# A change to a kernel

A Trainium2 kernel in raw Bass. Each change is traced through the code before it is run; then its result is given, and at the end why.

## The inputs

From the reference program:

~~~python
kernel_name = 'mk_seq_preln_d1_jaxref_r4_5c19c4'
~~~

The reference program's inputs, by name, type and shape:

~~~text
L0_attn_x: float32 [16, 512, 512]
L0_attn_Wq: float32 [256, 512]
L0_attn_Wk: float32 [256, 512]
L0_attn_Wv: float32 [512, 512]
L0_attn_Wog: float32 [512, 512]
L0_attn_Wig: float32 [8, 512]
L0_attn_big: float32 [8]
L0_attn_Wfg: float32 [8, 512]
L0_attn_bfg: float32 [8]
L0_attn_gamma: float32 [8, 64]
L0_attn_Wout: float32 [512, 512]
L0_ffn_w1: float32 [2048, 512]
L0_ffn_b1: float32 [2048]
L0_ffn_w2: float32 [512, 2048]
L0_ffn_b2: float32 [512]
~~~

## The kernel

This version passes the check below. Parts that the changes do not touch are left out, as marked.

~~~python
from contextlib import ExitStack
import concourse.bass as bass
from concourse import mybir
F32 = mybir.dt.float32
F16 = mybir.dt.float16
I32 = mybir.dt.int32
ALU = mybir.AluOpType
ACT = mybir.ActivationFunctionType
AX = mybir.AxisListType
P = 128
# ... lines 11 to 17 stand in the diff
TINY = 2.0 ** -100
HI, LO = 0, 1
def at(b, per, k):
    return b * per + k
class Chain:
    def __init__(self, b, per):
        self.b, self.per, self.n = b, per, 0
    def next(self):
        self.n += 1
        assert self.n <= self.per, self.n
        return at(self.b, self.per, self.n)
DVE_L, DVE_A = 3, 6 + 2 + 4 * 5 + 4 + 2
POOL_A = 4
def block_program(nc, x, Wq, Wk, Wv, Wog, Wig, big, Wfg, bfg, gamma, Wout, w1, b1, w2, b2, out):
    B, S, D = x.shape
    QK, DV_ALL = Wq.shape[0], Wv.shape[0]
    NH, DHV = gamma.shape
    DQ = QK // NH
    FF = w1.shape[0]
    T = S // P
    KD = D // P
    NF = FF // P
    HG = NH * DQ // P
    H4 = NH // HG
    VA = DHV + 1
    GATE_F = 32
    GROWS = GATE_F + NH
    ROW_C, ROW_EM, ROW_G = range(3)
    STACK = 2 * 32 + NH
    UNITS = FF * D // (P * D)
    LATE = S - P
    G_V, G_QK, G_O, G_OUT = range(4)
    C_V, C_QK, C_O, C_OUT = (g * D for g in range(4))
    W_GATE, W_V, W_QK, W_O, W_OUT, W_GELU, GAMMA = range(7)
    EARLY, LATER = slice(W_GATE, W_QK), slice(W_QK, GAMMA)
    assert (T, KD, HG, QK, DV_ALL) == (4, 4, 2, 256, D)
    U_GATE, U_V, U_K, U_Q, U_O, U_S = 0, 1, 2, 4, 6, 10
    U_Y = U_S + NH // 2
    X_PAIRS = (U_Y, U_Y)
    PA_USES = U_Y + T
    PS_USES = (1 + HG, 2 + HG)
    F_V, F_KEYS, F_SCORES = range(3)
    PS_FILLS = F_SCORES + HG
    U_F1, U_F2 = 0, NF
    U_T2 = -KD
    PF_USES = NF + T
    U_V2, U_GT, U_U = 0, 2, 3
    U_H = U_U + T - 1
    PH_USES = U_H + T
    gate_r = nc.dram_tensor("gate_r", (B, NH, S), F32, kind="Internal").ap()
    gate_w = nc.dram_tensor("gate_w", (B, NH, LATE), F32, kind="Internal").ap()
    with ExitStack() as ctx:
        def sb(name, shape, dt=F32):
            return ctx.enter_context(nc.sbuf_tensor(name, shape, dt))
        def pb(name):
            return ctx.enter_context(nc.psum_tensor(name, [P, 2, 512], F32))
        def sem(name):
            return ctx.enter_context(nc.semaphore(name))
        wT = sb("wT", [P, 2, KD, 4 * D], F16)
        wgT = sb("wgT", [P, KD, 2, P // 2], F16)
        w1T = sb("w1T", [P, KD, FF], F16)
        w2T = sb("w2T", [P, NF, D], F16)
        b1c = sb("b1c", [P, NF])
        b2r = sb("b2r", [P, D])
# ... lines 82 to 88 stand in the diff
        bound = sb("bound", [P, 7])
        floor2 = sb("floor2", [P, 6])
        wscale = sb("wscale", [P, 6])
        winv = sb("winv", [P, 6])
        gcol = sb("gcol", [P, KD])
        split_scale = sb("split_scale", [P, 2])
        evac = sb("evac", [P, 6])
        asum1, asum2 = sb("asum1", [P, UNITS // 2]), sb("asum2", [P, KD])
        w12 = sb("w12", [P, 4, 2])
        xin = sb("xin", [P, T, D])
        xres = sb("xres", [P, T, D])
        x1b = sb("x1b", [P, T, D])
        xT = sb("xT", [P, 2, T, KD, P], F16)
        hoT = sb("hoT", [P, T, 2, KD, P], F16)
        x2T = sb("x2T", [P, 2, T, KD, P], F16)
        qT = sb("qT", [P, HG, S])
        kT = sb("kT", [P, HG, S])
        qw = sb("qw", [P, HG, LATE])
        fcol = sb("fcol", [P, HG, T - 1])
        vaug = sb("vaug", [P, T, NH, VA])
        sig = sb("sig", [P, T, D])
        dec = sb("dec", [P, NH, S])
        ktok = sb("ktok", [P, T - 1, QK])
        cst = sb("cst", [P, T - 1, HG, VA])
        g32 = sb("g32", [P, 2, S])
        gT = sb("gT", [P, 2, NF, S], F16)
        stack = sb("stack", [STACK, S])
        gtok = sb("gtok", [P, T, 3, NH])
        stats = sb("stats", [P, T, 6])
        mean, dif, dev, ve, rstd = (sb(n, [P, T]) for n in ("mean", "dif", "dev", "ve", "rstd"))
        den, hsum, hvar, hinv = (sb(n, [P, NH]) for n in ("den", "hsum", "hvar", "hinv"))
        asums, thr, nthr = (w12[:, i, :] for i in (0, 2, 3))
        scratch = cst[:, :, :, :].rearrange("p c g n -> p (c g n)")
        ones, peaks, peak_col = scratch[:, 0:P], scratch[:, P:P + 7], scratch[:, P + 8:P + 9]
        PEAK_COLS = (EARLY, slice(LATER.start, LATER.stop + 1))
        gu, gl = g32[0:NH, 0, :], g32[0:NH, 1, :]
# ... lines 125 to 135 left out
        psh = ctx.enter_context(nc.psum_tensor("psh", [P, H4, 512], F32))
# ... lines 137 to 144 left out
        s_pchain = sem("s_pchain")
# ... lines 146 to 172 left out
        r_loaded = [sem(f"r_loaded{g}") for g in range(HG)]
# ... lines 174 to 176 left out
        pa_free = [sem("pa_free0"), sem("pa_free1")]
        pf_free = [sem("pf_free0"), sem("pf_free1")]
        ps_free = [sem("ps_free0"), sem("ps_free1")]
# ... lines 180 to 191 left out
        masked = sem("masked")
# ... lines 193 to 214 left out
        def pa_done(b, use):
            return pa_taken(b, use) + 1
        def x_index(b, k):
            return k if b == 0 else KD + X_PAIRS[k // 2] + k
        def ps_done(b, n):
            return at(b, PS_USES[n % 2], PS_USES[n % 2] - HG + n // H4 + 1)
        def in_ps(n):
            return n % H4 < 2
        def score_use(n):
            return U_S + 2 * (n // H4) + n % 2
        def score_bank(n):
            return ps[:, n % 2, :] if in_ps(n) else pa[:, score_use(n) % 2, :]
# ... lines 227 to 243 left out
        def per_head(ap, n):
            return ap.rearrange("p (a h) -> p a h", h=H4).unsqueeze(3).to_broadcast([P, HG, H4, n])
        by_bank = psh[:, :, 0:HG * VA].rearrange("p h (a v) -> p a h v", v=VA)
        heads, norms = by_bank[:, :, :, 0:DHV], by_bank[:, :, :, DHV]
        def by_head(ap):
            return ap.rearrange("p (a h v) -> p a h v", a=HG, h=H4)
# ... lines 250 to 261 left out
        def early_w2(n):
            return (dec[:, 0:T, :], dec[:, T:2 * T, :], xres[:, :, :],
# ... lines 264 to 275 left out
        def _(sp):
            sp.dma_start(xin[:, :, :], x[0].rearrange("(t p) d -> p t d", p=P)).then_inc(x_loaded, 16)
            for g, parts in enumerate(((Wv,), (Wq, Wk), (Wog,), (Wout,))):
# ... lines 279 to 283 left out
                if g == G_V:
# ... lines 285 to 287 left out
                    sp.dma_start(gate_bias[0:NH, :], big.unsqueeze(1)).then_inc(s_bias, 16)
                    sp.dma_start(gate_bias[GATE_F:GROWS, :], bfg.unsqueeze(1)).then_inc(s_bias, 16)
# ... lines 290 to 298 left out
            def residual(b, tiles):
                if isinstance(b, int) and b == 0:
                    sp.wait_ge(ps_fill, PS_FILLS)
                    sp.wait_ge(pa_fill, pa_filled(b, score_use(NH - 1)))
# ... lines 303 to 306 left out
            def gate_rows(b):
# ... lines 308 to 314 left out
                for g in range(HG):
                    sp.dma_start(dec[:, g * H4:(g + 1) * H4, :],
                                 gate_r[b, g * H4:(g + 1) * H4, :].rearrange("h s -> (h s)").partition_broadcast(P)
                                 .rearrange("p (h s) -> p h s", s=S)).then_inc(r_loaded[g], 16)
                sp.wait_ge(w_stored, at(b, 16, 16))
                for h in range(H4):
                    for g in range(HG):
                        sp.dma_start(qw[h * DQ:(h + 1) * DQ, g, :],
                                     gate_w[b, g * H4 + h, :].partition_broadcast(DQ)).then_inc(w_loaded, 16)
# ... lines 324 to 344 left out
            def heads_out(b, fb, transposed=None, load=None):
                for j in range(T):
# ... lines 347 to 352 left out
                    if j == T - 1:
                        residual(b, RES_TILES[2])
                    elif fb is not None:
                        store(fb, j, wait=False)
                    sp.dma_start(hoT[:, j, :, :, :].rearrange("p a k c -> p (a k) c"),
                                 head_parts[j % 2].rearrange("p a d -> p (a d)"),
                                 transpose=True).then_inc(hoT_loaded[j], 16)
                if fb is not None:
                    store(fb, T - 1)
            sp.wait_ge(pa_fill, x_index(0, KD - 1) + 1)
            load_x(1)
            gate_rows(0)
            for n in range(4):
                sp.wait_ge(s_tern, 4 * (n + 1))
                sp.dma_start(rows[:, 4 * n:4 * n + 4, :],
                             w2.rearrange("(n p) (c d) -> p n c d", p=P, d=D)[:, n, :, :]).then_inc(s_w12[1][n], 16)
            residual(0, RES_TILES[0])
            residual(0, RES_TILES[1])
            heads_out(0, None, lambda: sp.wait_ge(pa_fill, x_index(1, KD - 1) + 1), lambda: load_x(2))
            for b in range(1, B - 1):
                gate_rows(b)
                transpose_x2(b - 1)
                transpose_x(b + 1)
                heads_out(b, b - 1)
            gate_rows(B - 1)
            transpose_x2(B - 2)
            residual(B - 1, RES_TILES[1])
            heads_out(B - 1, B - 2)
            for t in range(T):
                store(B - 1, t)
            for t in range(T):
                sp.wait_ge(out_stored[t], 16 * B)
        @block.gpsimd
        def _(pool):
            nc.gpsimd.memset(gate_bias[:, :], 0.0)
            nc.gpsimd.memset(peak[:, :], 0.0)
# ... lines 389 to 395 stand in the diff
            nc.gpsimd.memset(half[:, :], -0.5)
# ... lines 397 to 405 stand in the diff
                pool.wait_ge(var1, at(b, 1, 1))
                nc.gpsimd.tensor_tensor(rstd[:, :], ve[:, :], half[:, 0:T], ALU.pow).then_inc(rstd1_ok, 1)
            def ternary_low():
                for u in range(0, UNITS, 2):
                    if u == 0:
                        pool.wait_ge(s_thr, 1)
# ... lines 412 to 425 stand in the diff
                pool.wait_ge(pa_free[U_Q % 2], pa_done(b, U_Q))
                nc.gpsimd.tensor_tensor(qw[:, :, :], qw[:, :, :], qT[:, :, P:S], ALU.mult).then_inc(qw_ok, 1)
            def head_norm(b, j):
                pool.wait_ge(hvar_ok, at(b, T, j + 1))
                nc.gpsimd.tensor_tensor(hinv[:, :], hvar[:, :], half[:, :], ALU.pow).then_inc(pool_a, 1)
                pool.wait_ge(pool_a, at(b, POOL_A, j + 1))
                hc = by_head(cent[j % 2])
                nc.gpsimd.tensor_tensor(hc, hc, per_head(hinv[:, :], DHV), ALU.mult).then_inc(hn_ok, 1)
            def gated_lo(b, j):
                pool.wait_ge(ho_hi, at(b, T, j + 1))
                nc.gpsimd.tensor_tensor(head_parts[j % 2][:, LO, :], cent[j % 2], head_parts[j % 2][:, HI, :],
                                        ALU.subtract).then_inc(ho_lo[j], 1)
            def residual_bias(b, t):
                use = U_Y + t
                pool.wait_ge(pa_free[use % 2], pa_done(b, use))
                if not (isinstance(b, int) and b == 0):
                    pool.wait_ge(out_stored[t], at(b, 16, 0))
                nc.gpsimd.tensor_tensor(x1b[:, t, :], xres[:, t, :], b2r[:, :], ALU.add).then_inc(x1b_ok, 1)
            def layer_norm2(b):
                pool.wait_ge(var2, at(b, 1, 1))
                nc.gpsimd.tensor_tensor(rstd[:, :], ve[:, :], half[:, 0:T], ALU.pow).then_inc(rstd2_ok, 1)
            layer_norm(0)
            def bounds(cols, step):
                n = cols.stop - cols.start
                pool.wait_ge(s_bound, step)
                nc.gpsimd.tensor_tensor(floor2[:, cols], bound[:, cols], half[:, 0:n], ALU.pow).then_inc(s_rbound, 1)
            bounds(EARLY, 1)
            bounds(LATER, 2)
            def sequence(b, ahead):
# ... lines 455 to 464 stand in the diff
                    head_norm(b, j)
                gated_lo(b, T - 1)
                for t in range(T):
                    if t == 1 and b + 2 < B:
                        layer_norm(b + 2)
                    residual_bias(b, t)
                layer_norm2(b)
            sequence(0, True)
            for b in range(1, B - 1):
                sequence(b, True)
            sequence(B - 1, False)
        @block.scalar
        def _(act):
            def sum_squares(g):
                if g == G_V:
                    act.wait_ge(s_const, 1)
                elif g is None:
                    act.wait_ge(s_sums, 1)
                else:
                    act.wait_ge(s_sums, 2)
                if g is None:
                    act.wait_ge(s_wload[4], 32)
                    nc.scalar.activation(sig[0:GROWS, 0, :], th, ACT.Square,
                                         accum_out=peak[0:GROWS, W_GATE:W_GATE + 1]).then_inc(s_sums, 1)
                else:
                    act.wait_ge(s_wload[g], 32 if g == G_QK else 16)
                    nc.scalar.activation(sig[:, :, :], group_rows(g), ACT.Square,
                                         accum_out=peak[:, W_V + g:W_V + g + 1]).then_inc(s_sums, 1)
            def weights_hi(*uses):
                for n in uses:
                    g, k = weight_use(n)
                    act.wait_ge(s_wfill, n + 1)
                    if n in (USES_V[0], USES_QK[0]):
                        act.wait_ge(s_scales, 1 if n == USES_V[0] else 2)
                    if g is None:
                        nc.scalar.activation(wgT[:, :, HI, 0:GROWS], wbank[w_bank(n)][:, 0:KD * GROWS].rearrange("p (k r) -> p k r", r=GROWS),
# ... lines 501 to 560 left out
            def gates(b, fb):
# ... lines 562 to 570 left out
                act.wait_ge(pa_free[U_GATE % 2], pa_done(b, U_GATE))
# ... lines 572 to 595 left out
            def value(b, t):
                if t == 0:
                    act.wait_ge(pa_fill, pa_filled(b, U_V))
                    bank, free = pa[:, U_V % 2, :], pa_free[U_V % 2]
                elif t == 1:
                    act.wait_ge(ps_fill, at(b, PS_FILLS, F_V + 1))
                    bank, free = ps[:, 1, :], ps_free[1]
                else:
                    act.wait_ge(ph_fill, at(b, PH_USES, U_V2 + t - 1))
                    bank, free = ph[:, t - 2, :], ph_free
                nc.scalar.activation(vaug[:, t, :, 0:DHV], bank.rearrange("p (h v) -> p h v", v=DHV),
                                     ACT.Copy, scale=evac[:, W_V:W_V + 1]).then_inc(free, 1)
            def output_gate(b, *ns):
                for n in ns:
                    use = U_O + n
                    act.wait_ge(pa_fill, pa_filled(b, use))
                    nc.scalar.activation(sig[:, n, :], pa[:, use % 2, :], ACT.Copy,
                                         scale=evac[:, W_O:W_O + 1]).then_inc(pa_free[use % 2], 1)
            def sigmoids(b):
                for n in (U_O + 2, U_O + 3):
                    act.wait_ge(pa_free[n % 2], pa_done(b, n))
                nc.scalar.activation(sig[:, :, :], sig[:, :, :], ACT.Sigmoid).then_inc(sig_ok, 1)
            def gate_columns(b):
                act.wait_ge(ph_fill, at(b, PH_USES, U_GT + 1))
                nc.scalar.activation(gtok[:, :, :, :], ph[:, 0, :].rearrange("p (t a h) -> p t a h", t=T, h=32)[:, :, 0:3, 0:NH],
                                     ACT.Copy).then_inc(ph_free, 1)
            def keys(b, *ns):
                for n in ns:
                    use = U_K + n
                    act.wait_ge(pa_fill, pa_filled(b, use))
                    nc.scalar.activation(kT[:, n, :], pa[:, use % 2, :], ACT.Copy,
                                         scale=evac[:, W_QK:W_QK + 1]).then_inc(pa_free[use % 2], 1)
            def queries(b, *ns):
                if 0 in ns:
                    act.wait_ge(r_stored, at(b, 16, 16))
                    act.wait_ge(w_stored, at(b, 16, 16))
                for n in ns:
                    use = U_Q + n
                    act.wait_ge(pa_fill, pa_filled(b, use))
# ... lines 635 to 641 stand in the diff
                    for j in range(T):
                        last = nc.scalar.activation(dec[:, h, tok(j)], dec[:, h, tok(j)], ACT.Exp,
                                                    bias=gtok[:, j, ROW_C, h:h + 1])
                    last.then_inc(d_ok, 1)
            def split2_hi(fb, ks):
                for k in ks:
                    act.wait_ge(pf_fill, pf_filled(fb, U_T2 + k))
                    nc.scalar.activation(x2T[:, HI, :, k, :], by_tile(pf[:, (U_T2 + k) % 2, :]), ACT.Copy,
                                         scale=X_SCALE).then_inc(x2t_hi, 1)
            def gelu(fb, f):
                use = U_F1 + f
                act.wait_ge(pf_fill, pf_filled(fb, use))
                if f >= 2:
                    act.wait_ge(gs_ok, at(fb, NF, f - 1))
                if f == 0:
                    act.wait_ge(gate_act, at(fb, 5, 5))
                nc.scalar.activation(g32[:, f % 2, :], pf[:, use % 2, :], ACT.Gelu, bias=b1c[:, f:f + 1],
                                     scale=1.0 / X_SCALE).then_inc(pf_free[use % 2], 1)
                act.wait_ge(pf_free[use % 2], pf_done(fb, use))
                nc.scalar.activation(gT[:, HI, f, :], g32[:, f % 2, :], ACT.Copy,
                                     scale=wscale[:, W_GELU:W_GELU + 1]).then_inc(g_hi, 1)
            def squares(b, j):
                act.wait_ge(ph_free, at(b, PH_USES, U_H + j + 1))
                nc.scalar.activation(square, cent[j % 2].rearrange("p (a s) -> p a s", a=2), ACT.Square).then_inc(sq_ok, 1)
            def gated_hi(b, j):
                act.wait_ge(gated_ok, at(b, T, j + 1))
                if j >= 2:
                    act.wait_ge(hoT_loaded[j - 2], at(b, 16, 16))
                nc.scalar.activation(head_parts[j % 2][:, HI, :], cent[j % 2], ACT.Copy).then_inc(ho_hi, 1)
            def sequence(b, fb, ahead):
                run_f = fb is not None
                if run_f and ahead:
                    tokens_hi(b + 1)
                gates(b, fb)
                if run_f:
                    keys(b, 1)
# ... lines 678 to 696 left out
                decay(b, 0)
                output_gate(b, 0)
                decay(b, 2)
                output_gate(b, 1)
                decay(b, 4)
                decay(b, 6)
# ... lines 703 to 757 left out
        def _(dve):
# ... lines 759 to 772 left out
            def bounds(cols, step):
# ... lines 774 to 782 left out
                else:
                    setup_step(nc.vector.tensor_copy(bound[:, known], peak_all[:, 0:n]))
                    gelu, wout, gmax = (bound[:, c:c + 1] for c in (W_GELU, W_OUT, GAMMA))
                    setup_step(nc.vector.tensor_scalar(gelu, gelu, float(D), None, ALU.add))
# ... lines 787 to 825 left out
            def thresholds():
                dve.wait_ge(s_abs, 4 + UNITS // 2)
                nc.vector.tensor_reduce(asums[:, 0:1], asum1[:, :], AX.X, ALU.add)
                nc.vector.tensor_reduce(asums[:, 1:2], asum2[:, :], AX.X, ALU.add).then_inc(s_asum, 1)
# ... lines 830 to 833 left out
            def ternary(*units):
                for u in units:
# ... lines 836 to 843 left out
                    nc.vector.scalar_tensor_tensor(tern(u), rows[:, u, :], thr[:, 0:1], low(u), ALU.is_ge,
                                                   ALU.subtract).then_inc(s_tern, 1)
            def ternary2(q):
# ... lines 847 to 854 left out
                nc.vector.scalar_tensor_tensor(tern(u), rows[:, u, :], thr[:, 1:2], low(u), ALU.is_ge,
                                               ALU.subtract).then_inc(s_tern2, 1)
            def mean_var(stats, order, ch):
                nc.vector.tensor_tensor(mean[:, :], stats[:, :, 1], stats[:, :, 4], ALU.add)
                nc.vector.tensor_tensor(dif[:, :], stats[:, :, 1], stats[:, :, 4], ALU.subtract)
                nc.vector.tensor_tensor(dev[:, :], stats[:, :, 2], stats[:, :, 5], ALU.add).then_inc(order, 1)
# ... lines 861 to 863 left out
                nc.vector.tensor_scalar(dev[:, :], dev[:, :], 1.0 / D, LN_EPS, ALU.mult, ALU.add).then_inc(order, 1)
                dve.wait_ge(order, ch.next())
            def norm_stats(b, *tiles):
                xstats = stats if b < 2 else ahead_stats
                for t in tiles:
# ... lines 869 to 871 left out
                    if t == T - 1:
# ... lines 873 to 876 left out
                        nc.vector.tensor_tensor(ve[:, :], dif[:, :], dev[:, :], ALU.add).then_inc(var1, 1)
# ... lines 878 to 882 left out
            def split_lo(b, ks):
                for k in ks:
                    n = x_index(b, k)
                    dve.wait_ge(x_hi, b * KD + k + 1)
                    nc.vector.scalar_tensor_tensor(xT[:, LO, :, k, :], by_tile(pa[:, n % 2, :]), X_SCALE, xT[:, HI, :, k, :],
                                                   ALU.mult, ALU.subtract).then_inc(pa_free[n % 2], 1)
# ... lines 889 to 896 left out
            def gate_decay(b, ch, between):
                dve.wait_ge(gate_lo, at(b, 1, 1))
                nc.vector.tensor_tensor(th, pa[0:GROWS, U_GATE % 2, :], th, ALU.add).then_inc(pa_free[U_GATE % 2], 1)
# ... lines 900 to 907 left out
                nc.vector.tensor_scalar(gu, ge, 1.0, None, ALU.add).then_inc(gate_dve, 1)
# ... lines 909 to 911 left out
                nc.vector.tensor_tensor(gf, gf, ge, ALU.add).then_inc(dve_a, 1)
# ... lines 913 to 916 left out
                nc.vector.tensor_tensor_scan(gu, gf, gi, 0.0, ALU.add, ALU.max).then_inc(gate_dve, 1)
                for j in range(T):
                    last = nc.vector.tensor_tensor_scan(gl[:, tok(j)], one[0:NH, :].to_broadcast([NH, P]), gf[:, tok(j)], 0.0,
                                                        ALU.mult, ALU.add)
# ... lines 921 to 927 left out
                nc.vector.tensor_tensor(ge[:, 0:LATE].rearrange("h (c s) -> h c s", s=P),
                                        th[0:NH, P:S].rearrange("h (c s) -> h c s", s=P),
                                        gu[:, P - 1:LATE:P].unsqueeze(2).to_broadcast(list(chunks)), ALU.add)
                nc.vector.tensor_tensor(gf[:, 0:LATE].rearrange("h (c s) -> h c s", s=P),
                                        stack[0:NH, 0:LATE].rearrange("h (c s) -> h c s", s=P),
                                        th[0:NH, P - 1:LATE:P].unsqueeze(2).to_broadcast(list(chunks)),
                                        ALU.add).then_inc(gate_dve, 1)
                between[1]()
            def split_parts(b, ch, use, whole, halves):
                for n in range(HG):
                    dve.wait_ge(pa_free[(use + n) % 2], pa_done(b, use + n))
# ... lines 939 to 942 left out
            def weigh_keys(b, chunks, src, free):
                n = len(chunks)
                nc.vector.tensor_tensor(ktok[:, chunks[0]:chunks[0] + n, :].rearrange("p c (h d) -> p c h d", d=DQ),
                                        src.rearrange("p (c h d) -> p c h d", c=n, d=DQ),
                                        gtok[:, chunks[0]:chunks[0] + n, ROW_G, :].unsqueeze(3).to_broadcast([P, n, NH, DQ]),
                                        ALU.mult).then_inc(free, 1)
            def keys_first(b):
                dve.wait_ge(ph_free, at(b, PH_USES, U_GT + 1))
                dve.wait_ge(ps_fill, at(b, PS_FILLS, F_KEYS + 1))
                weigh_keys(b, (0, 1), ps[:, 0, :], ps_free[0])
            def keys_last(b):
                dve.wait_ge(ps_fill, at(b, PS_FILLS, F_KEYS + 1))
                weigh_keys(b, (2,), ps[:, 1, 0:QK], ps_free[1])
# ... lines 956 to 958 left out
            def state(b, j):
# ... lines 960 to 966 left out
                for g in range(HG):
                    last = nc.vector.scalar_tensor_tensor(cst[:, j, g, :], cst[:, j - 1, g, :], fcol[:, g, j - 1:j],
                                                          ph[:, g, 0:VA], ALU.mult, ALU.add)
                last.then_inc(ph_free, 1)
            def weigh(b, n):
                if in_ps(n):
                    dve.wait_ge(ps_fill, at(b, PS_FILLS, F_SCORES + n // H4 + 1))
                else:
                    dve.wait_ge(pa_fill, pa_filled(b, score_use(n)))
                dve.wait_ge(d_ok, at(b, NH, n + 1))
                nc.vector.scalar_tensor_tensor(dec[:, n, :], score_bank(n), split_scale[:, 1:2], dec[:, n, :],
                                               ALU.mult, ALU.mult).then_inc((ps_free if in_ps(n) else pa_free)[n % 2], 1)
            def head_stats(b, j, ch):
# ... lines 980 to 984 left out
                den_of = den[:, :].rearrange("p (a h) -> p a h", h=H4)
                nc.vector.tensor_tensor(den_of, norms, gtok[:, j, ROW_EM, :].rearrange("p (a h) -> p a h", h=H4), ALU.max)
                nc.vector.tensor_reduce(hsum[:, :].rearrange("p (a h) -> p a h", h=H4), heads, AX.X,
                                        ALU.add).then_inc(dve_a, 1)
# ... lines 989 to 992 left out
                nc.vector.tensor_scalar(den[:, :], den[:, :], MLSTM_EPS, None, ALU.add).then_inc(dve_a, 1)
# ... lines 994 to 1001 left out
                nc.vector.tensor_reduce(hsum[:, :], square.rearrange("p a (h v) -> p (a h) v", v=DHV), AX.X,
                                        ALU.add).then_inc(dve_a, 1)
# ... lines 1004 to 1006 left out
                nc.vector.scalar_tensor_tensor(hvar[:, :], hsum[:, :], 1.0 / DHV, den[:, :], ALU.mult,
                                               ALU.add).then_inc(hvar_ok, 1)
# ... lines 1009 to 1015 left out
            def residual(b, t, ch):
# ... lines 1017 to 1022 left out
                nc.vector.scalar_tensor_tensor(xres[:, t, :], pa[:, use % 2, :], evac[:, W_OUT:W_OUT + 1], xres[:, t, :],
                                               ALU.mult, ALU.add).then_inc(pa_free[use % 2], 1)
                dve.wait_ge(pa_free[use % 2], pa_done(b, use))
                nc.vector.bn_stats(stats[:, t, :], xres[:, t, :]).then_inc(dve_a, 1)
                dve.wait_ge(dve_a, ch.next())
                if t == T - 1:
                    mean_var(stats, dve_a, ch)
                    nc.vector.tensor_tensor(ve[:, :], dif[:, :], dev[:, :], ALU.add).then_inc(var2, 1)
# ... lines 1031 to 1048 left out
            def result(fb, t):
# ... lines 1050 to 1052 left out
                nc.vector.scalar_tensor_tensor(x1b[:, t, :], pf[:, use % 2, :], winv[:, W_GELU:W_GELU + 1], x1b[:, t, :],
                                               ALU.mult, ALU.add).then_inc(pf_free[use % 2], 1)
            def sequence(b, fb, ahead):
# ... lines 1056 to 1076 left out
                def hidden(*fs):
                    if run_f:
                        for f in fs:
                            gelu_lo(fb, f, b if ahead else None)
                if run_f:
                    if ahead:
# ... lines 1083 to 1169 left out
        def _(pe):
            PARTS = ((HI, HI), (HI, LO), (LO, HI))
            def weights(*uses):
                for n in uses:
# ... lines 1174 to 1179 left out
                    elif k == 0:
# ... lines 1181 to 1223 left out
            def take_pa(b, use):
                count = pa_taken(b, use)
                if not (isinstance(count, int) and count == 0):
                    pe.wait_ge(pa_free[use % 2], count)
# ... lines 1228 to 1234 left out
            def transposes(b, ks):
                for k in ks:
                    n = x_index(b, k)
                    bank = pa[:, n % 2, :]
                    if n >= 2:
                        pe.wait_ge(pa_free[n % 2], n // 2)
# ... lines 1241 to 1245 left out
            def x_ready(b):
                if isinstance(b, int) and b <= 1:
                    for n in (x_index(b, KD - 2), x_index(b, KD - 1)):
                        pe.wait_ge(pa_free[n % 2], n // 2 + 1)
                else:
                    pe.wait_ge(xT_loaded, at(b, 16, -16))
# ... lines 1252 to 1267 left out
            def late_values(b, t):
                if not (isinstance(b, int) and b == 0):
                    pe.wait_ge(ph_free, at(b, PH_USES, 0))
                if t == 1:
                    if not (isinstance(b, int) and b == 0):
                        pe.wait_ge(ps_free[1], at(b, PS_USES[1], 0))
                    bank, fill = ps[:, 1, :], ps_fill
                else:
                    bank, fill = ph[:, t - 2, :], ph_fill
                token_products(bank, xT[:, :, t, :, :], C_V).then_inc(fill, 1)
# ... lines 1278 to 1294 left out
            def key_tokens_all(b):
                for n in range(HG):
                    pe.wait_ge(pa_free[(U_K + n) % 2], pa_done(b, U_K + n))
                if not (isinstance(b, int) and b == 0):
                    pe.wait_ge(ps_free[0], at(b, PS_USES[0], 0))
                    pe.wait_ge(ph_free, at(b, PH_USES, 0))
                pe.wait_ge(ps_free[1], at(b, PS_USES[1], 1))
                key_tokens(0, ps[:, 0, 0:QK])
                key_tokens(1, ps[:, 0, QK:2 * QK])
                key_tokens(2, ps[:, 1, 0:QK]).then_inc(ps_fill, 1)
            def outer(b, j):
                take_ph(b, U_U + j)
                if j == 2:
                    pe.wait_ge(ps_free[1], at(b, PS_USES[1], 2))
                if j == 0:
                    pe.wait_ge(ps_free[0], at(b, PS_USES[0], 1))
                    pe.wait_ge(pa_free[U_V % 2], pa_done(b, U_V))
                    pe.wait_ge(ps_free[1], at(b, PS_USES[1], 1))
                    pe.wait_ge(ph_free, at(b, PH_USES, U_V2 + 2))
                for g in range(HG):
                    for h in range(H4):
                        own = slice(h * DQ, (h + 1) * DQ)
                        last = nc.tensor.matmul(ph[own, g, 0:VA], ktok[:, j, g * P + h * DQ:g * P + (h + 1) * DQ],
                                                vaug[:, j, g * H4 + h, :], start=True, stop=True)
                last.then_inc(ph_fill, 1)
            def scores(b, g):
                heads_of = range(g * H4, (g + 1) * H4)
                for n in heads_of:
                    if not in_ps(n):
                        take_pa(b, score_use(n))
                    else:
                        pe.wait_ge(ps_free[n % 2], ps_done(b, n) - 1)
                if g == 0:
                    pe.wait_ge(kq_split, at(b, 2, 2))
                for j in range(T):
                    for i, (ks, qs) in enumerate(PARTS):
                        for h, n in enumerate(heads_of):
                            rows_of = slice(h * DQ, (h + 1) * DQ)
                            last = nc.tensor.matmul(score_bank(n)[:, tok(j)], k_halves[rows_of, ks, g, tok(j)],
                                                    q_halves[rows_of, qs, g, tok(j)], start=(i == 0), stop=(i == 2))
                            if j == T - 1 and i == 2 and h > 0:
                                last.then_inc(ps_fill if in_ps(n) else pa_fill, 1)
# ... lines 1337 to 1346 stand in the diff
                    for g in range(HG):
                        for h in range(H4):
                            own = slice(h * DQ, (h + 1) * DQ)
                            nc.tensor.matmul(psh[:, h, g * VA:(g + 1) * VA], qw[own, g, tok(j - 1)], cst[own, j - 1, g, :],
                                             start=(g == 0), stop=False, skip_group_check=True)
            def chunk_head(b, j, h):
                g, i = divmod(h, H4)
                last = nc.tensor.matmul(psh[:, i, g * VA:(g + 1) * VA], dec[:, h, tok(j)], vaug[:, j, h, :],
                                        start=(j == 0 and g == 0), stop=(g == HG - 1), skip_group_check=True)
                if h == NH - 1:
                    last.then_inc(ph_fill, 1)
            def project(b, t):
                pe.wait_ge(hoT_loaded[t], at(b, 16, 16))
                tokens(b, U_Y + t, hoT[:, t, :, :, :], C_OUT)
            def transposes2(fb, ks):
                for k in ks:
                    bank = take_pf(fb, U_T2 + k)
                    for t in range(T):
                        if k == 0:
                            pe.wait_ge(xn2_ok, at(fb, T, t + 1))
                        last = nc.tensor.transpose(bank[:, tok(t)], xres[:, t, tok(k)], ident[:, :])
                    last.then_inc(pf_fill, 1)
            def up(fb, f):
                bank = take_pf(fb, U_F1 + f)
                for k in range(KD):
                    if f == 0 and isinstance(fb, int) and fb == B - 1:
                        pe.wait_ge(pf_free[(U_T2 + k) % 2], pf_done(fb, U_T2 + k))
                    elif f == 0 and k == 0:
                        pe.wait_ge(x2T_loaded, at(fb, 16, 16))
                    for part in (HI, LO):
                        last = nc.tensor.matmul(bank, w1T[:, k, tok(f)], x2T[:, part, :, k, :],
                                                start=(k == 0 and part == HI), stop=(k == KD - 1 and part == LO))
                last.then_inc(pf_fill, 1)
            def down(fb, t, fs, b=None, j=None):
                bank = take_pf(fb, U_F2 + t) if fs[0] == 0 else pf[:, (U_F2 + t) % 2, :]
                if j is not None:
                    chunk_state(b, j)
                for f in fs:
                    if t == 0 and (f % 4 == 0 or f >= NF - 4):
                        pe.wait_ge(gs_ok, at(fb, NF, max(f + 1, min(f + 4, NF - 4))))
                    for part in (HI, LO):
                        last = nc.tensor.matmul(bank, gT[:, part, f, tok(t)], w2T[:, f, :],
                                                start=(f == 0 and part == HI), stop=(f == NF - 1 and part == LO),
                                                skip_group_check=True)
                        if f == NF - 1 and part == LO:
                            last.then_inc(pf_fill, 1)
                        if j is not None:
                            chunk_head(b, j, 2 * (f - fs[0]) + part)
            QUARTERS = [range(NF // 4 * i, NF // 4 * (i + 1)) for i in range(4)]
            def sequence(b, fb, ahead):
                def hidden(*fs):
                    if fb is not None:
                        for f in fs:
                            up(fb, f)
                def model(t, *quarters):
                    if fb is not None:
                        for q in quarters:
                            down(fb, t, QUARTERS[q])
                def chunk(j, t, q):
                    if fb is not None:
                        down(fb, t, QUARTERS[q], b, j)
                    else:
                        chunk_state(b, j)
                        for h in range(NH):
                            chunk_head(b, j, h)
                first = fb is None
                def prepare(*uses):
                    if first:
                        weights(*uses)
                if first:
                    weights_ready(USE_GATE)
                gates(b)
                prepare(*USES_QK[0:2])
                if first:
                    weights_ready(*USES_V)
# ... lines 1422 to 1428 stand in the diff
                    if first and t == 0:
                        maxima(3, 1, 2)
                    if t in (0, T - 1):
                        prepare(USES_QK[2 if t == 0 else 3])
                prepare(*USES_O[0:2])
                if first:
                    weights_ready(*USES_QK)
                for n in range(HG):
                    features(b, U_K + n, C_QK + QK + n * P)
                    prepare(USES_O[n + 2])
                gate_columns(b)
                for n in range(HG):
                    features(b, U_Q + n, C_QK + n * P)
                if first:
                    weights_ready(*USES_O)
                key_tokens_all(b)
                for n in range(T):
                    tokens(b, U_O + n, xT[:, :, n, :, :], C_O)
                    if first and n == 1:
                        weight_sums()
                outer(b, 0)
                hidden(0, 1)
                for n in range(NH):
                    if n % H4 == 0:
                        scores(b, n // H4)
                    if first:
                        ternary_transpose(n)
                    hidden(2 + n)
                def between(q):
                    if first:
                        ternary2_transpose(q)
                def transpose_next(*ks):
                    if first:
                        weights_ready(*(USES_OUT[k] for k in ks))
                        transposes(b + 1, ks)
                def weights_out(*ks):
                    if first:
                        used = (score_use(NH - 2), score_use(NH - 1))
                        for k, n in zip(ks, used if ks[0] == 0 else (x_index(b + 1, 0), x_index(b + 1, 1))):
                            pe.wait_ge(pa_free[k % 2], pa_done(b, n) if ks[0] == 0 else n // 2 + 1)
                        weights(*(USES_OUT[k] for k in ks))
                outer(b, 1)
                hidden(10, 11, 12)
                outer(b, 2)
                hidden(13, 14, 15)
                model(0, 0)
                chunk(0, 0, 1)
                weights_out(0, 1)
                between(0)
                model(0, 2, 3)
                chunk(1, 1, 0)
                between(1)
                transpose_next(0, 1)
                model(1, 1, 2)
                chunk(2, 1, 3)
                weights_out(2, 3)
                between(2)
                model(2, 0, 1)
                chunk(3, 2, 2)
                transpose_next(2, 3)
                model(2, 3)
                between(3)
                if first:
# ... lines 1492 to 1506 stand in the diff
            maxima(2, 0, 1)
            transposes(0, (2, 3))
            weights(USE_GATE)
            x_ready(0)
            sequence(0, None, True)
            for b in range(1, B - 1):
                sequence(b, b - 1, True)
            sequence(B - 1, B - 2, False)
            transposes2(B - 1, range(KD))
            for f in range(NF):
                up(B - 1, f)
            for t in range(T):
                down(B - 1, t, range(NF))
_INS = ["x", "Wq", "Wk", "Wv", "Wog", "Wig", "big", "Wfg", "bfg", "gamma", "Wout"]
_FFN = ["w1", "b1", "w2", "b2"]
def kernel(**inputs):
    import numpy as np
    import concourse.bacc as bacc
    from concourse.bass_utils import run_bass_kernel_spmd
    nc = bacc.Bacc("TRN2", target_bir_lowering=False, num_devices=1)
    arrays, args = {}, []
    for name in [f"L0_attn_{n}" for n in _INS] + [f"L0_ffn_{n}" for n in _FFN]:
        a = np.ascontiguousarray(inputs[name])
        arrays[name] = a
        args.append(nc.dram_tensor(name, a.shape, mybir.dt.from_np(a.dtype), kind="ExternalInput").ap())
    shape = inputs["L0_attn_x"].shape
    out = nc.dram_tensor("out", shape, F32, kind="ExternalOutput").ap()
    block_program(nc, *args, out)
    return run_bass_kernel_spmd(nc, [arrays], core_ids=[0]).results[0]["out"]
~~~

## The check

Each version is built for the chip and then run in the instruction-level simulator with its race detector on. The run must end, and the outputs must be finite and agree with the reference within bounds. A version can fail by a data race, a semaphore race, a deadlock, NaN or inf, wrong values, a read of memory that it has not written, or a refusal by the build. The simulator fills memory that was never written with NaN and refuses most reads of bytes that still belong to an earlier tile.

## Change 1, to the kernel above

~~~diff
--- before.py
+++ after.py
@@ -11,7 +11,6 @@
 CAP = 15.0
 MLSTM_EPS = 1e-6
 LN_EPS = 1e-5
-MASKED = -30000.0
 X_SCALE = 2.0 ** 11
 H_SCALE = 2.0 ** 12
 TOP = 2.0 ** 15
@@ -82,7 +81,6 @@
         gate_bias = sb("gate_bias", [GROWS, 1])
         ident = sb("ident", [P, P])
         ident16 = sb("ident16", [P, P], F16)
-        causal = sb("causal", [P, P])
         one = sb("one", [P, 1])
         half = sb("half", [P, NH])
         peak = sb("peak", [P, 7])
@@ -389,7 +387,6 @@
             nc.gpsimd.memset(th, 0.0).then_inc(s_const, 1)
             nc.gpsimd.memset(wgT[:, :, :, :], 0.0)
             nc.gpsimd.memset(ident[:, :], 0.0)
-            nc.gpsimd.memset(causal[:, :], 0.0)
             nc.gpsimd.memset(one[:, :], 1.0)
             nc.gpsimd.memset(stack[:, :], 0.0)
             nc.gpsimd.memset(ones, 1.0)
@@ -397,9 +394,7 @@
             nc.gpsimd.memset(vaug[:, :, :, DHV:VA], 1.0).then_inc(s_pchain, 1)
             pool.wait_ge(s_pchain, 1)
             nc.gpsimd.affine_select(out=ident[:, :], in_=ident[:, :], compare_op=ALU.not_equal, fill=1.0,
-                                    base=0, pattern=[[-1, P]], channel_multiplier=1)
-            nc.gpsimd.affine_select(out=causal[:, :], in_=causal[:, :], compare_op=ALU.is_ge, fill=MASKED,
-                                    base=0, pattern=[[1, P]], channel_multiplier=-1).then_inc(s_pchain, 1)
+                                    base=0, pattern=[[-1, P]], channel_multiplier=1).then_inc(s_pchain, 1)
             pool.wait_ge(s_pchain, 2)
             nc.gpsimd.tensor_copy(ident16[:, :], ident[:, :]).then_inc(s_ident, 1)
             def layer_norm(b):
@@ -412,14 +407,15 @@
                     if u >= 4:
                         pool.wait_ge(s_tern, u - 3)
                     nc.gpsimd.tensor_scalar(low(u), rows[:, u, :], nthr[:, 0:1], None, ALU.is_le).then_inc(s_low[0], 1)
-            def decay(b):
-                for n in range(NH // 2):
-                    if n % 2 == 0:
-                        pool.wait_ge(r_loaded[n // 2], at(b, 16, 16))
-                    rows_of = dec[:, 2 * n:2 * n + 2, :].rearrange("p h (t s) -> p (h t) s", s=P)
-                    nc.gpsimd.tensor_tensor(rows_of, rows_of,
-                                            causal[:, :].unsqueeze(1).to_broadcast([P, 2 * T, P]),
-                                            ALU.add).then_inc(masked, 1)
+            def earlier_only(b, n):
+                for h in (2 * n, 2 * n + 1):
+                    if in_ps(h):
+                        pool.wait_ge(ps_free[h % 2], ps_done(b, h))
+                    else:
+                        pool.wait_ge(pa_free[h % 2], pa_done(b, score_use(h)))
+                rows_of = dec[:, 2 * n:2 * n + 2, :].rearrange("p h (t s) -> p (h t) s", s=P)
+                nc.gpsimd.affine_select(out=rows_of, in_=rows_of, compare_op=ALU.is_ge, fill=0.0, base=0,
+                                        pattern=[[0, 2 * T], [1, P]], channel_multiplier=-1).then_inc(masked, 1)
             def weigh_queries(b):
                 pool.wait_ge(fcol_ok, at(b, 1, 1))
                 pool.wait_ge(pa_free[(U_Q + 1) % 2], pa_done(b, U_Q + 1))
@@ -455,10 +451,11 @@
                 first = isinstance(b, int) and b == 0
                 if first:
                     layer_norm(b + 1)
-                decay(b)
                 if first:
                     ternary_low()
                 weigh_queries(b)
+                for n in range(NH // 2):
+                    earlier_only(b, n)
                 head_norm(b, 0)
                 for j in range(1, T):
                     gated_lo(b, j - 1)
@@ -635,7 +632,8 @@
                     nc.scalar.activation(qT[:, n, :], pa[:, use % 2, :], ACT.Copy,
                                          scale=evac[:, W_GELU:W_GELU + 1]).then_inc(pa_free[use % 2], 1)
             def decay(b, first):
-                act.wait_ge(masked, at(b, NH // 2, first // 2 + 1))
+                if first % H4 == 0:
+                    act.wait_ge(r_loaded[first // H4], at(b, 16, 16))
                 if first == 0:
                     act.wait_ge(ph_free, at(b, PH_USES, U_GT + 1))
                 for h in (first, first + 1):
@@ -1337,10 +1335,7 @@
             def chunk_state(b, j):
                 take_ph(b, U_H + j)
                 if j == 0:
-                    for n in range(2):
-                        pe.wait_ge(ps_free[n], at(b, PS_USES[n], PS_USES[n]))
-                    for n in (NH - 2, NH - 1):
-                        pe.wait_ge(pa_free[n % 2], pa_done(b, score_use(n)))
+                    pe.wait_ge(masked, at(b, NH // 2, NH // 2))
                 if j == 1:
                     pe.wait_ge(qw_ok, at(b, 1, 1))
                 if j > 0:
@@ -1422,7 +1417,7 @@
                 for t in range(T):
                     if t == 0:
                         tokens(b, U_V, xT[:, :, t, :, :], C_V)
-                    else:
+                    elif b != 1:
                         if first and t == 2:
                             pe.wait_ge(s_bound, 2)
                         late_values(b, t)
@@ -1492,15 +1487,22 @@
                     weights_ready(*USES_OUT)
                 project(b, 0)
                 model(3, 0, 1)
+                if first:
+                    x_ready(1)
+                    late_values(1, 1)
                 between(4)
                 project(b, 1)
                 model(3, 2, 3)
+                if first:
+                    late_values(1, 2)
                 between(5)
+                if first:
+                    late_values(1, 3)
                 project(b, 2)
                 between(6)
                 between(7)
                 project(b, 3)
-                if ahead:
+                if ahead and not first:
                     x_ready(b + 1)
             weights(*USES_V)
             transposes(0, (0, 1))
~~~

### Trace

1. The diff by hunk.
 - Hunks 1, 2: constant `MASKED` and SBUF tile `causal` [P, P] go.
 - Hunks 3, 4: the `causal` memset and `affine_select` go; the `s_pchain` increment moves to the `ident` select.
 - Hunk 5: Pool `decay(b)` (add of the mask to `dec`, `masked` +1 four times) becomes `earlier_only(b, n)`, a select on `dec` after `ps_free`/`pa_free` waits.
 - Hunk 6: its place moves to after `weigh_queries`.
 - Hunk 7: the scalar `decay` waits `r_loaded[first // H4]` instead of `masked`.
 - Hunk 8: `chunk_state` j = 0 waits `masked` instead of two `ps_free` and two `pa_free` waits.
 - Hunks 9, 10: `late_values(1, 1..3)` move from sequence 1 into the end of sequence 0, with `x_ready(1)` moved up; ps bank 1, both ph banks, `ps_fill`, `ph_fill`.

2. Setup chain. The `vaug` memset makes `s_pchain` 1, Pool waits 1, the `ident` select makes it 2, Pool waits 2, then `tensor_copy(ident16, ident)`. The copy's source is exactly what the second wait covers. No printed line still names `causal` or `MASKED`. The hunk frees 512 bytes per partition.

3. Does the new select keep the right half? The old mask had base 0, pattern [[1, P]], multiplier -1, `is_ge`: keep where s - p >= 0. The new pattern [[0, 8], [1, 128]] matches `rows_of` [P, 2*4, 128]; the first dimension contributes 0, so again s - p >= 0 is kept in each 128-wide tile. Key is the partition, query the column, as in `score_bank(n)[:, tok(j)]`. Fill 0.0 after the product equals exp(-30000) = 0 times the score. Operands are SBUF, float32, on Pool; each core touches its own 16 partitions, so the Trainium skill's warning about Pool cores reading each other's output does not bite. About a step of 0 in the select's pattern the Trainium skill does not say.

4. What does the unmasked exponential hold? For s < p in a tile, `dec` becomes exp(row + `ROW_C`), which can be greater than 1, because the forget sum between s and p now enters with the opposite sign. Across up to 127 steps that could be large, and with a forget gate near one half it nears float32 overflow (about 88.7). The gate bias values are not printed. Even an inf, or inf * 0 in `weigh`, lies only where `affine_select` places 0.0: nothing reads `dec` between the `weigh` of a head and the select. The kept half s >= p is unchanged. A residual risk remains if intermediates are screened for inf.

5. Scalar `decay` reads DMA data directly. The DMA of group g increments `r_loaded[g]` by 16; first = 0 waits `r_loaded[0]` >= 16b+16, first = 4 waits `r_loaded[1]`, first = 2 and 6 follow on the same engine with the same group's data. One DMA per batch and semaphore, the full 16 awaited. The printed order 0, 2, 4, 6 supports it. `ROW_C` is covered by the `ph_free` wait at first = 0.

6. Does Pool wait for every `weigh`? With `PS_USES` = (3, 4):
 - n=0: `ps_done(b,0)` = 3b+2 on `ps_free[0]`, `ps_done(b,1)` = 4b+3 on `ps_free[1]`.
 - n=1: heads 2, 3, uses 10, 11, banks 0, 1, matching h % 2.
 - n=2: 3b+3 and 4b+4, the last increments of the batch.
 - n=3: heads 6, 7, uses 12, 13.
 These increments sit on the `weigh` of that very head, so completion of the vector write precedes the Pool read. `ps_free[1]` gets value, keys_last, weigh 1, weigh 5: four, chained by PE waits of 1, 2 and 3, so no other increment can stand in.

7. `chunk_state` dropped the bank waits. PSUM holds 8 banks; `psh` is 4 banks, and pa plus pf would be 4 more, so ps and ph must overlay `psh` (declaration lines are left out). The first chunk write therefore needs ps free. `masked` >= 4b+4 follows the n=2 select, which waited 3b+3 and 4b+4; ph is covered by `take_ph(b, U_H + j)`. The four increments come from one queue, so the fourth implies all `dec` halves selected before `chunk_head` reads them.

8. Can this block? Pool reaches the selects after `ternary_low()` and `weigh_queries`. In batch 0, PE already passes all eight `ternary_transpose(n)` before chunk 0; the body is left out, but 16 units over eight calls suggests all ternaries are needed there. `weigh_queries` waits `fcol_ok`, whose data `state(b, 1)` uses, and `take_ph` for the heads comes after state; its other wait is the query evacuation. None of these needs chunk 0. For b >= 1 Pool first ends `layer_norm2(b-1)`, on which the old scalar `decay` also depended, even earlier in the batch.

9. Overwriting `dec` for batch b+1: the SP waits before the row DMA are left out. They must already cover the last PE read of `dec`, since `chunk_head` reads it; the Pool write precedes that read through `masked`. Thus no new unordered write arises.

10. Moved `late_values`. `x_index(1, 2)` = 4+14+2 = 20 and 21 for k = 3, so `x_ready(1)` waits `pa_free[0]` and `[1]` >= 11. Those transposes came in `transpose_next(2, 3)`, before `project(0, 0)`. The `split_lo` increments follow `x_hi`, so both halves of xT are written. Project 0 brings `pa_free[0]` only to 12, later than 11.

11. Banks: `late_values(1, 1)` waits `ph_free` >= 10 (`PH_USES` = 6+4) and `ps_free[1]` >= 4. The tenth `ph_free` is head 3's evacuation, fed by chunk 3, already issued. So the overlaid `psh` banks are all read out before ps bank 1 is written, and bank collisions, which the Trainium skill's PSUM page says the chip reports and does not arbitrate, are ordered away. Could `between(4..7)` use these banks? Their body is left out; since between(0) to between(3) run while heads occupy `psh`, pf is the plausible home.

12. Could PE stall there? The vector engine would have to hold head 3's statistics behind something PE issues after between(3) and project 0. The vector order is left out; head 3's result feeds `hoT_loaded[3]` and comes naturally before the residuals, and residual 0 is already fed. The values wait in ps and ph until sequence 1 on the scalar engine, and projects 1 to 3 use pa only.

13. Counts: `ps_fill` goes 4 to 5 for the value, then keys 6, as `at(1, 4, F_V+1)` = 5 expects. `ph_fill` gives 11 and 12 to `U_V2`, then 13 to the gate columns. `elif b != 1` drops exactly those three calls, whether b = 1 comes from the loop or is B-1. `if ahead and not first` drops the end `x_ready(1)`, moved up and not lost. The `s_bound` guard concerned only the first batch, long passed.

14. Weighing. Every wait removed from `chunk_state` has a substitute that implies it, and the counts match. The riskiest new access is the in-place select on `dec`, closed by `pool.wait_ge(ps_free[h % 2], ps_done(b, h))`, its pa twin and `pe.wait_ge(masked, at(b, NH // 2, NH // 2))`. Left over are overflow in the discarded half, first, and a stall through unseen vector order, second. The forecast is that the version passes.

Verdict before the run: it passes the check (chance of passing: 80 in 100).

### Result

The version passed the check. It also gave the right result on a Trainium2 chip.

## Why change 1 passed

A near version deadlocked:

~~~text
DeadlockException: Deadlock detected!
simulate(): machine quiescent with 61 timeline(s) still parked — deadlock:
  core 0 I-104: parked on SemWait { wait: SyncWait { sync_type: semaphore, id: 210, ant_name: Some("ho_lo0"), wait_mode: sem_ge_imm, wait_value: Some(1), wait_reg: None }, receive_overhead_ns: 0 }
  core 0 I-1718: parked on SemWait { wait: SyncWait { sync_type: semaphore, id: 179, ant_name: Some("ph_free"), wait_mode: sem_ge_imm, wait_value: Some(7), wait_reg: None }, receive_overhead_ns: 8 }
[cut]
~~~

From that version to this one:

~~~diff
--- before.py
+++ after.py
@@ -455,4 +455,6 @@
                     ternary_low()
                 weigh_queries(b)
+                for n in range(NH // 2):
+                    earlier_only(b, n)
                 head_norm(b, 0)
                 for j in range(1, T):
~~~

The most breakable point is the handover of `dec` from vector to Pool to PE. `chunk_state` now has only `pe.wait_ge(masked, at(b, NH // 2, NH // 2))` at j == 0, which stands for the four bank waits it replaced. It is met by the four calls `for n in range(NH // 2): earlier_only(b, n)`. Each call first waits `ps_done` or `pa_done` of its two heads and then increments `masked`, so the wait for 4b+4 implies that every `weigh` and every select has finished.

The near version defines `earlier_only` but lacks that loop. No printed line then increments `masked`, and PE's first `chunk_state` waits for 4 for ever. `chunk_head` never gives the seventh `ph_fill`, so head statistics never free `ph` for the seventh time. The parked wait `ph_free` >= 7 matches `squares(0, 0)`: U_H + 0 + 1 = 6 + 1. The wait on `ho_lo0` >= 1 is likely the sync engine's before the first `hoT` transpose; its increment is in `gated_lo`, further down the same chain. PE's own wait is not in the printed part of the message. The deciding rule, that a wait needs a line that increments its semaphore, comes from the code. The near version on a chip: not run.

The trace in hindsight. The forecast was right. Steps 6 to 8 decided it: the select's waits cover each `weigh`, `masked` >= 4b+4 replaces the bank waits, and nothing Pool needs before the selects waits on chunk 0. Steps 7, 8, 9, 11 and 12 rested partly on left-out lines: the PSUM overlay, the ternary and state waits, the row DMA's waits, the bodies of `between`, the vector order. The pass, in the simulator and on the chip, settles for the inputs run the stall of step 12, the overflow doubt of step 4 and the select with a step of 0 in step 3.

To carry over. When several bank waits are replaced by one wait on another engine's semaphore, check that the new producer is actually called the full number of times per batch, waits for everything the removed waits covered, and needs nothing that comes after the new wait.
